# A change to a kernel

A Trainium2 kernel in raw Bass. Each change is traced through the code before it is run; then its result is given, and at the end why.

## The inputs

From the reference program:

~~~python
kernel_name = 'mk_flamingo_gated_d2_seqx_r8_8f299c'
~~~

The reference program's inputs, by name, type and shape:

~~~text
x: float32 [8, 128, 256]
ctx_2048: float32 [8, 128, 256]
g_xattn: float32 [2]
g_ffn: float32 [2]
L0_xattn_gamma: float32 []
L0_ffn_gate_w: float32 [256, 768]
L0_ffn_up_w: float32 [256, 768]
L0_ffn_down_w: float32 [768, 256]
L0_ffn_gate_scale: float32 [768]
L0_ffn_up_scale: float32 [768]
L0_ffn_down_scale: float32 [256]
L1_xattn_Wq: float32 [256, 256]
L1_xattn_bq: float32 [256]
L1_xattn_Wkv: float32 [256, 512]
L1_xattn_bkv: float32 [512]
L1_xattn_Wp: float32 [256, 256]
L1_xattn_bp: float32 [256]
L1_ffn_Wr: float32 [256, 12]
L1_ffn_br: float32 [12]
L1_ffn_w1: float32 [12, 256, 640]
L1_ffn_b1: float32 [12, 640]
L1_ffn_w2: float32 [12, 640, 256]
L1_ffn_b2: float32 [12, 256]
L1_ffn_Wp1: float32 [256, 128]
L1_ffn_bp1: float32 [128]
L1_ffn_Wp2: float32 [128, 1]
L1_ffn_bp2: float32 [1]
~~~

## The kernel

This version passes the check below. Parts that the changes do not touch are left out, as marked.

~~~python
from contextlib import ExitStack
import concourse.bass as bass
from concourse import mybir
F32 = mybir.dt.float32
F16 = mybir.dt.float16
BF16 = mybir.dt.bfloat16
F8 = mybir.dt.float8e4
I32 = mybir.dt.int32
U32 = mybir.dt.uint32
ALU = mybir.AluOpType
ACT = mybir.ActivationFunctionType
AX = mybir.AxisListType
P = 128
MAGIC = 12582912.0
UP = 256.0
UP2 = UP * UP
HUP = 64.0
OFF16 = 1024.0
EPS = 1e-5
def flamingo_gated_two_layers(
    nc, x, ctx, g_xattn, g_ffn, gamma, gate_w, up_w, down_w, gate_scale, up_scale, down_scale,
    Wq, bq, Wkv, bkv, Wp, bp, Wr, br, w1, b1, w2, b2, Wp1, bp1, Wp2, bp2, out,
):
    NB, S, D = x.shape
    KC = D // P
    T = NB * S
    F = gate_w.shape[1]
    FT = F // P
    HA = 8
    NJ = HA // 2
    H = 16
    HD = D // H
    NPAIR = H // 2
    E, _, I = w1.shape
    IT = I // P
    TOPK = 3
    assert S == P and T == 1024 and D == 256
    C_B1, C_GS, C_US = 0, E * IT, E * IT + FT
    C_BV = C_US + FT
    C_BP1 = C_BV + KC
    NV = C_BP1 + 1
    with ExitStack() as stack:
        def sb(name, shape, dt=F32):
            return stack.enter_context(nc.sbuf_tensor(name, shape, dt))
        def view(region, offset, shape, dt=F32):
            n = 1
            for size in shape[1:]:
                n *= size
            per = 2 if dt in (F16, BF16) else 1 if dt == F8 else 4
            flat = region[:, offset // 4:(offset + n * per) // 4]
            flat = flat if dt == F32 else flat.bitcast(dt)
            names = " ".join(f"d{i}" for i in range(len(shape) - 1))
            return flat.rearrange(f"p ({names}) -> p {names}", **{f"d{i}": v for i, v in enumerate(shape[1:])})
        def sem(name):
            return stack.enter_context(nc.semaphore(name))
        slot = [stack.enter_context(nc.psum_tensor(f"slot{i}", [P, 1024], F32)) for i in range(2)]
        tbank = [stack.enter_context(nc.psum_tensor(f"tbank{i}", [P, 512], F32)) for i in range(2)]
        obank = stack.enter_context(nc.psum_tensor("obank", [P, 512], F32))
        mbank = stack.enter_context(nc.psum_tensor("mbank", [P, 512], F32))
# ... lines 60 to 90 left out
        WQ, WK, WV, WP = (slice(i * D, (i + 1) * D) for i in range(4))
        NF = 2 * KC * F + FT * D
# ... lines 93 to 110 left out
        ones_half = sb("ones_half", [P, 2, 32])
# ... lines 112 to 129 left out
        vout = sb("vout", [P, KC])
# ... lines 131 to 144 left out
        vT = sb("vT", [P, KC, 2, P])
        msb = sb("msb", [P, 2, P])
        mT = sb("mT", [P, 2 * P], BF16)
        pA = view(stage, 0, [P, NJ, 2, KC, D])
        rz = sb("rz", [P, D])
        uz = sb("uz", [P, D])
        xh = sb("xh", [P, KC, P], F16)
# ... lines 152 to 170 left out
        NE = 2
        NP = 4
# ... lines 173 to 177 left out
        oh = sb("oh", [P, KC, P], F16)
        ol = sb("ol", [P, KC, P], F16)
# ... lines 180 to 205 left out
        WB = KC * I * 2
# ... lines 207 to 210 left out
        TW = 512
        NTH = T // TW
# ... lines 213 to 247 left out
        xn_ready = [sem(f"xn_ready{i}") for i in range(4)]
        turned = {k: sem(f"turned_{k}") for k in ("ffn", "q", "out", "moe")}
        high_ready = {k: sem(f"high_ready_{k}") for k in ("ffn", "q", "out", "moe")}
        low_ready = {k: sem(f"low_ready_{k}") for k in ("ffn", "q", "out", "moe")}
        ctx_copied = sem("ctx_copied")
        ctx_turned = sem("ctx_turned")
        vT_ready = sem("vT_ready")
        qk_split = sem("qk_split")
        q_high_masked = sem("q_high_masked")
        q_low_masked = sem("q_low_masked")
        smax_filled = sem("smax_filled")
        max_ready = sem("max_ready")
        max_turned = sem("max_turned")
        mT_ready = sem("mT_ready")
        sexp_filled = sem("sexp_filled")
        pA_ready = sem("pA_ready")
        uz_filled = sem("uz_filled")
        uz_read = sem("uz_read")
        ffn_filled = sem("ffn_filled")
        tanh_ready = sem("tanh_ready")
        fuse_ready = sem("fuse_ready")
        down_filled = sem("down_filled")
        down_read = sem("down_read")
        q_read = sem("q_read")
        q_filled = sem("q_filled")
        q_stacked = sem("q_stacked")
        q_turned = sem("q_turned")
        qT_ready = sem("qT_ready")
        qsc_ready = sem("qsc_ready")
        att_filled = sem("att_filled")
# ... lines 278 to 309 left out
        stored = sem("stored")
        pool_waited = sem("pool_waited")
        act_waited = sem("act_waited")
        bias_placed = sem("bias_placed")
        Y_CREDIT = 2 * NB
        HF_BUFS = 4
        BY_DVE = (7, 15)
        NU = 2 * NJ
        FU = FT // 2
        EARLY = {4: ("smax", 1), 5: ("smax", 3), 6: ("smax", 5), 7: ("smax", 7),
                 9: ("sexp", 1), 10: ("sexp", 3), 11: ("sexp", 5), 12: ("sexp", 7)}
        LATE = {0: ("ffn", 0), 1: ("ffn", 1), 2: ("ffn", 2),
                3: ("smax", 0), 4: ("smax", 2), 5: ("smax", 4), 6: ("smax", 6),
                8: ("sexp", 0), 9: ("sexp", 2), 10: ("sexp", 4), 11: ("sexp", 6)}
        def unit(table, s, has_a, has_b):
            kind, k = table.get(s, (None, 0))
            return (kind, k) if (kind == "ffn" and has_b or kind in ("smax", "sexp") and has_a) else (None, 0)
        def moved(b, h):
            if h in BY_DVE:
                return pT_by_dve, len(BY_DVE) * b + sorted(BY_DVE).index(h) + 1
            rest = [i for i in range(H) if i not in BY_DVE]
            return pT_by_act, len(rest) * b + rest.index(h) + 1
        mb16 = mbank[:, :].bitcast(BF16).rearrange("p (c t) -> p c t", t=P)
        th16 = [t[:, :].bitcast(F16).rearrange("p (c t) -> p c t", t=P) for t in tbank]
        tb16 = [t[:, :].bitcast(BF16).rearrange("p (c t) -> p c t", t=P) for t in tbank]
        pbank, xbank = tbank
        pb16 = th16[0]
        sb16 = [t[:, :].bitcast(BF16).rearrange("p (n c t) -> p n c t", n=2, t=P) for t in slot]
        NSMALL = 18
        NCONST = 5
        block = stack.enter_context(nc.Block())
        @block.sync
        def _(sp):
            sp.dma_start(cs[:, :, :], ctx.rearrange("b s d -> s b d")).then_inc(in_x, 16)
            sp.dma_start(xs[:, :, :], x.rearrange("b s d -> s b d")).then_inc(in_x, 16)
            vec = lambda a, n: a.rearrange("(t p) -> t p", p=P) if n else a
            small = [
                (rows[C_B1:C_B1 + E * IT, :], b1.rearrange("e (t p) -> (e t) p", p=P)),
# ... lines 348 to 377 left out
            def load_expert(e, par):
                sp.dma_start(w1f[par][:, :, :],
                             w1[e, :, :].rearrange("(k p) n -> p k n", p=P)).then_inc(in_w[par], 16)
                sp.dma_start(w2f[par][:, :, :],
                             w2[e, :, :].rearrange("(t p) n -> p t n", p=P)).then_inc(in_w[par], 16)
# ... lines 383 to 396 left out
        def _(pool):
            def sync(ins):
                ins.then_inc(consts_pool, 1)
                sync.n += 1
                pool.wait_ge(consts_pool, sync.n)
# ... lines 402 to 409 left out
            def root(n, k):
                pool.wait_ge(var_ready[k], n + 1)
                nc.gpsimd.tensor_tensor(rstd[:, k:k + 1], ve[:, k:k + 1], neg_half[:, 0:1],
                                        ALU.pow).then_inc(rstd_ready[k], 1)
            def mask_q(n, u, dst, src, done):
                if u == 0:
                    pool.wait_ge(qk_split, n + 1)
                    pool.sem_inc(pool_waited, 1)
                nc.gpsimd.tensor_scalar(dst[:, u, :], src[:, :], hmask[:, u:u + 1], 0.0, ALU.mult,
                                        ALU.add).then_inc(done, 1)
            def round_probs(b, h):
                pool.wait_ge(exp_ready, H * b + h + 1)
                pool.sem_inc(pool_waited, 1)
                nc.gpsimd.tensor_scalar(p16[:, h % NP, :], ex[:, h % NE, :], 255.0, OFF16,
                                        ALU.mult, ALU.add).then_inc(p_rounded, 1)
            def body(b, first, has_a, has_b):
                for s in range(H):
                    if s == 0:
                        pool.wait_ge(qsc_ready, b + 1)
                    pool.wait_ge(negmax_ready, H * b + s + 1)
                    nc.gpsimd.tensor_tensor(nb[:, s:s + 1], nmx[:, s:s + 1], qsc[:, s:s + 1],
                                            ALU.mult).then_inc(bias_ready, 1)
                    if s >= 1:
                        round_probs(b, s - 1)
                    elif not first:
                        round_probs(b - 1, H - 1)
                    if s == 0 and has_a:
                        root(b + 2, 0)
                    if s in (2, 3) and has_a:
                        for u in range((s - 2) * HA // 2, (s - 1) * HA // 2):
                            mask_q(b + 2, u, qmh, qh, q_high_masked)
                    if s in (5, 6, 7, 8) and has_a:
                        for u in range((s - 5) * 2, (s - 4) * 2):
                            mask_q(b + 2, u, qml, ql, q_low_masked)
                    if s == 4 and has_b:
                        root(b + 1, 2)
                    if s == 9 and not first:
                        root(b - 1, 3)
                    if s == 13 and has_a:
                        root(b + 2, 1)
            pool.wait_ge(consts_dve, 1)
            for n in range(2):
                root(n, 0)
                for u in range(HA):
                    mask_q(n, u, qmh, qh, q_high_masked)
                for u in range(HA):
                    mask_q(n, u, qml, ql, q_low_masked)
                root(n, 1)
# ... lines 458 to 479 left out
        def _(pe):
            mm = nc.tensor.matmul
            def split_mm(dst, a, al, w, wl_, extra=()):
                n = len(a)
                last = None
                for k in range(n):
                    for lhs, rhs in ((a[k], w[k]), (a[k], wl_[k]), (al[k], w[k])):
                        first = k == 0 and lhs is a[0] and rhs is w[0]
                        last = mm(dst, lhs, rhs, start=first, stop=(k == n - 1 and lhs is al[k]))
                return last
            pe.wait_ge(consts_pool, NCONST)
            pe.wait_ge(consts_dve, 1)
            pe.wait_ge(in_small, 16 * NSMALL)
            nc.tensor.transpose(mbank[:, 0:NV], rows[0:NV, :], identf[0:NV, 0:NV]).then_inc(vecs_turned, 1)
            pe.wait_ge(in_x, 32)
            for u in range(2):
# ... lines 496 to 538 left out
            def turn(src, done):
                for k in range(KC):
                    last = nc.tensor.transpose(mbank[:, k * P:(k + 1) * P], src[:, k * P:(k + 1) * P], identf[:, :])
                last.then_inc(done, 1)
            def turn_ctx(n):
                pe.wait_ge(ctx_copied, n + 1)
                turn(csb, ctx_turned)
            def scores_max(n, u):
                pe.wait_ge(q_high_masked, HA * n + u + 1)
                if u == 0:
                    if not isinstance(n, int) or n > 0:
                        pe.wait_ge(ffn_read, FU * n)
                else:
                    pe.wait_ge(max_ready, NU * n + u)
                for t in range(2):
                    last = mm(xbank[:, t * 256:t * 256 + 256], qmh[:, u, t * P:(t + 1) * P], kh[:, :],
                              start=True, stop=True)
                last.then_inc(smax_filled, 1)
            def turn_max(n):
                pe.wait_ge(max_ready, NU * n + NU)
                pe.wait_ge(vT_ready, n + 1)
                for t in range(2):
                    last = nc.tensor.transpose(mbank[:, t * P:(t + 1) * P], msb[:, t, :], identf[:, :])
                last.then_inc(max_turned, 1)
            def scores_exp(n, u):
                j, par = u // 2, u % 2
                pe.wait_ge(q_low_masked, HA * n + u + 1)
                if u == 0:
                    pe.wait_ge(mT_ready, n + 1)
                else:
                    pe.wait_ge(pA_ready, NU * n + u)
                r = slice(32 * j, 32 * j + 32)
                for t in range(2):
                    dst = xbank[:, t * 256:t * 256 + 256]
                    key = slice(t * P, (t + 1) * P)
                    mm(dst, kh[:, key], qmh[:, u, :], start=True, stop=False)
                    mm(dst, kh[:, key], qml[:, u, :], start=False, stop=False)
                    mm(dst, kl[:, key], qmh[:, u, :], start=False, stop=False)
                    last = mm(dst, sel[r, par, :], mT[r, :], start=False, stop=True)
                last.then_inc(sexp_filled, 1)
            def values_a(n):
                for what in range(2):
                    for par in range(2):
                        for t in range(2):
                            for j in range(NJ):
                                if what == 0 and par == 0 and t == 0:
                                    pe.wait_ge(pA_ready, NU * n + 2 * j + 2)
                                lhs = vT[:, t, par, 32 * j:32 * j + 32] if what == 0 else ones_half[:, par, :]
                                last = mm(mbank[32 * j:32 * j + 32, what * D:(what + 1) * D], lhs,
                                          pA[:, j, par, t, :], start=(par == 0 and t == 0),
                                          stop=(par == 1 and t == 1))
                last.then_inc(uz_filled, 1)
            def turn_x(n, k, kind):
                pe.wait_ge(xn_ready[k], n + 1)
                turn(xn[k], turned[kind])
            def ffn_up(n, u):
                if u == 0:
                    pe.wait_ge(low_ready["ffn"], n + 1)
                else:
                    pe.wait_ge(ffn_read, FU * n + u)
                for w, base in ((wg, 0), (wu, 256)):
                    for i in range(2):
                        f = (2 * u + i) * P
                        for k in range(KC):
                            for part in (xh, xl):
                                last = mm(xbank[:, base + i * P:base + (i + 1) * P], w[:, k, f:f + P], part[:, k, :],
                                          start=(k == 0 and part is xh), stop=(k == KC - 1 and part is xl))
                last.then_inc(ffn_filled, 1)
            def ffn_down(n):
                pe.wait_ge(fuse_ready, n + 1)
                for i in range(FT):
                    for part in (fh, fl):
                        last = mm(mbank[:, 0:D], part[:, i, :], wd[:, i, :],
                                  start=(i == 0 and part is fh), stop=(i == FT - 1 and part is fl))
                last.then_inc(down_filled, 1)
            def queries(n):
                pe.wait_ge(low_ready["q"], n + 1)
                split_mm(mbank[:, 0:D], [xqh[:, k, :] for k in range(KC)], [xql[:, k, :] for k in range(KC)],
                         [wah[:, k, WQ] for k in range(KC)], [wal[:, k, WQ] for k in range(KC)]).then_inc(q_filled, 1)
            def turn_q(n, half):
                if half == 0:
                    pe.wait_ge(q_stacked, n + 1)
                for c in range(half * NPAIR // 2, (half + 1) * NPAIR // 2):
                    last = nc.tensor.transpose(mb16[:, c, :],
                                               qst[:, 2 * c:2 * c + 2, :].rearrange("p a b -> p (a b)"), identb[:, :])
                last.then_inc(q_turned, 1)
            def scores(b, s, first):
                if s % (H // 2) == 0:
                    pe.wait_ge(qT_ready, 2 * b + s // (H // 2) + 1)
                if s >= 2:
                    pe.wait_ge(exp_ready, H * b + s - 1)
                elif not first:
                    pe.wait_ge(exp_ready, H * (b - 1) + H + s - 1)
                for t in range(2):
                    last = mm(slot[s % 2][:, t * 512:(t + 1) * 512], qT[:, s // 2, s % 2, :],
                              kT[:, s // 2, t * 512:(t + 1) * 512], start=True, stop=True)
                last.then_inc(att_filled, 1)
            def turn_probs(b, h, first):
                pe.wait_ge(p_rounded, H * b + h + 1)
                if h >= 1:
                    pe.wait_ge(*moved(b, h - 1))
                elif not first:
                    pe.wait_ge(*moved(b - 1, H - 1))
                for c in range(NB):
                    last = nc.tensor.transpose(pb16[:, c, :], p16[:, h % NP, c * P:(c + 1) * P], identh[:, :])
                last.then_inc(p_turned, 1)
            def values_c(b, h, first):
                pe.wait_ge(*moved(b, h))
                if h == 0 and not first:
                    pe.wait_ge(o_normed, b)
                for c in range(NB):
                    last = mm(obank[:, h * HD:(h + 1) * HD], pT[:, h % 2, c, :],
                              vint[:, c, h * HD:(h + 1) * HD], start=(c == 0), stop=(c == NB - 1))
                last.then_inc(pv_done, 1)
            def turn_out(n):
                pe.wait_ge(o_normed, n + 1)
                turn(on, turned["out"])
            def project(n):
                pe.wait_ge(low_ready["out"], n + 1)
                split_mm(mbank[:, 0:D], [oh[:, k, :] for k in range(KC)], [ol[:, k, :] for k in range(KC)],
                         [wah[:, k, WP] for k in range(KC)], [wal[:, k, WP] for k in range(KC)]).then_inc(proj_filled, 1)
            def m_use(b, s, first, has_a, has_b):
                t, n, m = b - 1, b + 1, b + 2
                if s == 0 and has_b:
                    turn_x(n, 1, "ffn")
                if s == 1:
                    if has_b:
                        pe.wait_ge(low_ready["ffn"], n + 1)
                    else:
                        pe.wait_ge(low_ready["moe"], t)
                    turn_q(b, 1)
                if s == 2 and has_a:
                    pe.wait_ge(qT_ready, 2 * b + 2)
                    turn_ctx(m)
                if s == 4 and has_b:
                    pe.wait_ge(qT_ready, 2 * b + 2)
                    if has_a:
                        pe.wait_ge(vT_ready, m + 1)
                    ffn_down(n)
                if s == 5 and not first:
                    if has_b:
                        pe.wait_ge(down_read, n + 1)
                    else:
                        pe.wait_ge(qT_ready, 2 * b + 2)
                    turn_out(t)
                if s == 6 and has_b:
                    if not first:
                        pe.wait_ge(low_ready["out"], t + 1)
                    turn_x(n, 2, "q")
                if s == 7 and has_b:
                    queries(n)
                if s == 8 and has_a:
                    pe.wait_ge(q_read, n + 1)
                    turn_max(m)
                if s == 9 and not first:
                    if has_a:
                        pe.wait_ge(mT_ready, m + 1)
                    elif has_b:
                        pe.wait_ge(q_read, n + 1)
                    project(t)
                if s == 10 and has_b:
                    if first:
                        pe.wait_ge(mT_ready, m + 1)
                    else:
                        pe.wait_ge(proj_read, t + 1)
                    turn_q(n, 0)
                if s == 11 and not first:
                    if has_b:
                        pe.wait_ge(qT_ready, 2 * n + 1)
                    turn_x(t, 3, "moe")
            def body(b, first, has_a, has_b):
                n, m, t = b + 1, b + 2, b - 1
                for s in range(H):
                    scores(b, s, first)
                    m_use(b, s, first, has_a, has_b)
                    extra(b, *unit(EARLY, s, has_a, has_b))
                    if s >= 3:
                        turn_probs(b, s - 3, first)
                    elif not first:
                        turn_probs(b - 1, H + s - 3, False)
                    if s >= 4:
                        values_c(b, s - 4, first)
                    elif not first:
                        values_c(b - 1, H + s - 4, False)
                    extra(b, *unit(LATE, s, has_a, has_b))
                    if s == 12 and has_a:
                        if first:
                            pe.wait_ge(qT_ready, 2 * n + 1)
                        else:
                            pe.wait_ge(low_ready["moe"], t + 1)
                        values_a(m)
            def extra(b, kind, k):
                if kind == "smax":
                    scores_max(b + 2, k)
                if kind == "sexp":
                    scores_exp(b + 2, k)
                if kind == "ffn":
                    ffn_up(b + 1, k)
            def front_a(n):
                turn_ctx(n)
                for u in range(NU):
                    scores_max(n, u)
                turn_max(n)
                for u in range(NU):
                    scores_exp(n, u)
                values_a(n)
            front_a(0)
            turn_x(0, 1, "ffn")
            for u in range(FU):
                ffn_up(0, u)
            ffn_down(0)
            turn_x(0, 2, "q")
            queries(0)
            turn_q(0, 0)
            pe.wait_ge(qT_ready, 1)
            front_a(1)
            body(0, True, True, True)
# ... lines 756 to 759 left out
            L = NB - 1
# ... lines 761 to 763 left out
            values_c(L, H - 1, False)
            turn_out(L)
            project(L)
            turn_x(L, 3, "moe")
            pe.wait_ge(low_ready["moe"], NB)
            for b in range(NB):
                tok = slice(b * P, (b + 1) * P)
                last = split_mm(mbank[:, b * E:(b + 1) * E], [th_all[:, k, tok] for k in range(KC)],
                                [tl_all[:, k, tok] for k in range(KC)], [wrh[:, k, :] for k in range(KC)],
                                [wrl[:, k, :] for k in range(KC)])
# ... lines 774 to 826 left out
            pe.wait_ge(tail_act, 1)
            mm(tbank[0][:, 0:NB], wp2b[:, :], hid[:, :], start=True, stop=True).then_inc(tail_pe, 1)
        @block.scalar
        def _(act):
# ... lines 831 to 856 left out
            act.sem_inc(h_relu, 4)
            def high(n, kind, dst):
                act.wait_ge(turned[kind], n + 1)
                fn(dst[:, :, :], mbank[:, 0:D].rearrange("p (k t) -> p k t", k=KC), ACT.Copy,
                   scale=UP).then_inc(high_ready[kind], 1)
            def place_values(n):
                act.wait_ge(ctx_turned, n + 1)
                src = mbank[:, 0:D].rearrange("p (t j a d) -> p t j a d", t=KC, j=NJ, a=2)
                for par in range(2):
                    dst = vT[:, :, par, :].rearrange("p t (j a d) -> p t j a d", j=NJ, a=2)
                    last = fn(dst[:, :, :, par, :], src[:, :, :, par, :], ACT.Copy)
                last.then_inc(vT_ready, 1)
            def negate_max(n):
                act.wait_ge(max_turned, n + 1)
                fn(mT[:, :], mbank[:, 0:2 * P], ACT.Copy, scale=-1.0).then_inc(mT_ready, 1)
            def exp_a(n, u):
                act.wait_ge(sexp_filled, NU * n + u + 1)
                fn(pA[:, u // 2, u % 2, :, :].rearrange("p t q -> p (t q)"), xbank[:, :],
                   ACT.Exp, scale=0.25 / UP2).then_inc(pA_ready, 1)
            def tanh_gate(n, u):
                act.wait_ge(ffn_filled, FU * n + u + 1)
                for i in range(2):
                    f = 2 * u + i
                    last = fn(th[:, f, :], xbank[:, i * P:(i + 1) * P], ACT.Tanh, scale=half_gs[:, f:f + 1])
                last.then_inc(tanh_ready, 1)
            def place_q(n, half):
                act.wait_ge(q_turned, 2 * n + half + 1)
                c = slice(half * NPAIR // 2, (half + 1) * NPAIR // 2)
                for par in range(2):
                    r = slice(64 * par, 64 * par + 64)
                    last = fn(qT[r, c, par, :], mb16[r, c, :], ACT.Copy)
                last.then_inc(qT_ready, 1)
            def high_out(n):
                act.wait_ge(turned["out"], n + 1)
                for k in range(KC):
                    last = fn(oh[:, k, :], mbank[:, k * P:(k + 1) * P], ACT.Identity, scale=vout[:, k:k + 1])
                last.then_inc(high_ready["out"], 1)
            def high_moe(n):
                act.wait_ge(turned["moe"], n + 1)
                act.sem_inc(act_waited, 1)
                fn(th_all[:, :, bass.ts(n, P)], mbank[:, 0:D].rearrange("p (k t) -> p k t", k=KC), ACT.Copy,
                   scale=UP).then_inc(high_ready["moe"], 1)
            def move_probs(b, h):
                if h in BY_DVE:
                    return
                act.wait_ge(p_turned, H * b + h + 1)
                fn(pT[:, h % 2, :, :].rearrange("p c t -> p (c t)"), pbank[:, :].bitcast(F16), ACT.Copy,
                   bias=-OFF16).then_inc(pT_by_act, 1)
            def exp_c(b, s):
                act.wait_ge(bias_ready, H * b + s + 1)
                fn(ex[:, s % NE, :], slot[s % 2][:, :], ACT.Exp, scale=qsc[:, s:s + 1],
                   bias=nb[:, s:s + 1], accum_out=sm[:, s:s + 1]).then_inc(exp_ready, 1)
            def extra(b, kind, k):
                if kind == "sexp":
                    exp_a(b + 2, k)
                if kind == "ffn":
                    tanh_gate(b + 1, k)
            def body(b, first, has_a, has_b):
                n, m, t = b + 1, b + 2, b - 1
                for s in range(H):
                    if s == 0 and has_b:
                        high(n, "ffn", xh)
                    if s == 1:
                        place_q(b, 1)
                    if s == 2 and has_a:
                        place_values(m)
                    if s == 5 and not first:
                        high_out(t)
                    if s == 6 and has_b:
                        high(n, "q", xqh)
                    if s == 8 and has_a:
                        negate_max(m)
                    if s == 10 and has_b:
                        place_q(n, 0)
                    if s == 11 and not first:
                        high_moe(t)
                    extra(b, *unit(EARLY, s, has_a, has_b))
                    if s >= 1:
                        exp_c(b, s - 1)
                    elif not first:
                        exp_c(b - 1, H - 1)
                    if s >= 3:
                        move_probs(b, s - 3)
                    elif not first:
                        move_probs(b - 1, H + s - 3)
                    extra(b, *unit(LATE, s, has_a, has_b))
            def front_a(n):
                place_values(n)
                negate_max(n)
                for u in range(NU):
                    exp_a(n, u)
            front_a(0)
            high(0, "ffn", xh)
            for u in range(FU):
                tanh_gate(0, u)
            high(0, "q", xqh)
            place_q(0, 0)
            front_a(1)
# ... lines 955 to 969 left out
            def expert(e, e2, par):
                act.wait_ge(bias_placed, e + 1)
                for n in range(G1):
                    i = n % IT
                    act.wait_ge(h_filled, G1 * e + n + 1)
                    act.wait_ge(h_split, G1 * e + n + 1)
                    bank = [slot[0][:, 0:512], slot[0][:, 512:1024], slot[1][:, 0:512], slot[1][:, 512:1024]][
                        (par * G1 + n) % 4]
                    fn(hf[:, (par * G1 + n) % HF_BUFS, :], bank, ACT.Relu, scale=HUP / UP2,
                       bias=b1e[par][:, i:i + 1]).then_inc(h_relu, 1)
# ... lines 980 to 988 left out
        def _(dve):
# ... lines 990 to 1025 left out
            dve.wait_ge(vecs_turned, 1)
            nc.vector.tensor_copy(vecs[:, :], mbank[:, 0:NV]).then_inc(vecs_ready, 1)
            dve.wait_ge(gates_tanh, 1)
            dve.wait_ge(vecs_ready, 1)
# ... lines 1030 to 1098 left out
            nc.vector.tensor_copy(wffn16[:, :], wffn8).then_inc(ffn_w16, 1)
            def stats(n, k):
                nc.vector.bn_stats(st6[:, :], xs[:, bass.ds(n, 1), :].rearrange("p o d -> p (o d)"))
                dve.drain()
                nc.vector.bn_aggr(mv[:, k, :], st6[:, :])
                dve.drain()
                ts(ve[:, k:k + 1], mv[:, k, 1:2], EPS, None, ALU.add).then_inc(var_ready[k], 1)
            def norm(n, k):
                dve.wait_ge(rstd_ready[k], n + 1)
                ts(xn[k][:, :], xs[:, bass.ds(n, 1), :].rearrange("p o d -> p (o d)"), mv[:, k, 0:1],
                   rstd[:, k:k + 1], ALU.subtract, ALU.mult).then_inc(xn_ready[k], 1)
            def low(n, kind, dst, high, scale=None):
                dve.wait_ge(high_ready[kind], n + 1)
                for k in range(KC):
                    last = stt(out=dst[:, k, :], in0=mbank[:, k * P:(k + 1) * P],
                               scalar=UP if scale is None else scale[:, k:k + 1], in1=high[:, k, :],
                               op0=ALU.mult, op1=ALU.subtract)
                last.then_inc(low_ready[kind], 1)
            def split_qk(n):
                nc.vector.tensor_copy(csb[:, :], cs[:, n, :]).then_inc(ctx_copied, 1)
                norm(n, 0)
                dve.drain()
                ts(kh[:, :], csb[:, :], UP, None, ALU.mult)
                ts(qh[:, :], xn[0][:, :], UP, None, ALU.mult)
                dve.drain()
                stt(out=kl[:, :], in0=csb[:, :], scalar=UP, in1=kh[:, :], op0=ALU.mult, op1=ALU.subtract)
                last = stt(out=ql[:, :], in0=xn[0][:, :], scalar=UP, in1=qh[:, :], op0=ALU.mult, op1=ALU.subtract)
                last.then_inc(qk_split, 1)
            def max_a(n, u):
                dve.wait_ge(smax_filled, NU * n + u + 1)
                c = 32 * (u // 2) + u % 2
                nc.vector.reduce_max(msb[:, :, c:c + 1].rearrange("p t a -> p (t a)"),
                                     xbank[:, :].rearrange("p (t l) -> p t l", t=2), AX.X).then_inc(max_ready, 1)
            def add_a(n):
                dve.wait_ge(uz_filled, n + 1)
                nc.vector.reciprocal(rz[:, :], mbank[:, D:2 * D])
                dve.drain()
                tt(uz[:, :], mbank[:, 0:D], rz[:, :], ALU.mult).then_inc(uz_read, 1)
                dve.wait_ge(uz_read, n + 1)
                stt(out=xs[:, n, :], in0=uz[:, :], scalar=gate_a[:, :], in1=xs[:, n, :], op0=ALU.mult, op1=ALU.add)
                dve.drain()
            def fuse(n, u):
                part = slice(2 * u, 2 * u + 2)
                dve.wait_ge(tanh_ready, FU * n + u + 1)
                stt(out=fa[:, part, :].rearrange("p f t -> p (f t)"),
                    in0=th[:, part, :].rearrange("p f t -> p (f t)"), scalar=1.0, in1=xbank[:, 0:256],
                    op0=ALU.add, op1=ALU.mult)
                dve.drain()
                for i in range(2):
                    f = 2 * u + i
                    last = stt(out=fa[:, f, :], in0=fa[:, f, :], scalar=fuse_sc[:, f:f + 1],
                               in1=xbank[:, 256 + i * P:256 + (i + 1) * P], op0=ALU.mult, op1=ALU.mult)
                last.then_inc(ffn_read, 1)
            def split_fused(n):
                dve.wait_ge(ffn_read, FU * n + FU)
                nc.vector.tensor_copy(fh[:, :, :], fa[:, :, :])
                dve.drain()
                tt(fl[:, :, :], fa[:, :, :], fh[:, :, :], ALU.subtract).then_inc(fuse_ready, 1)
            def add_ffn(n):
                dve.wait_ge(down_filled, n + 1)
                tt(yb[:, :], mbank[:, 0:D], dsb[:, :], ALU.mult).then_inc(down_read, 1)
                dve.wait_ge(down_read, n + 1)
                tt(xs[:, n, :], xs[:, n, :], yb[:, :], ALU.add)
                dve.drain()
            def quantise_q(n):
                dve.wait_ge(q_filled, n + 1)
                stt(out=qf[:, :], in0=mbank[:, 0:D], scalar=1.0 / UP2, in1=bqb[:, :], op0=ALU.mult,
                    op1=ALU.add).then_inc(q_read, 1)
                dve.wait_ge(q_read, n + 1)
                q3 = qf[:, :].rearrange("p (h d) -> p h d", d=HD)
                nc.vector.tensor_reduce(qam[:, :], q3, op=ALU.max, axis=AX.X, apply_absolute_value=True)
                dve.drain()
                ts(qsn[:, :], qam[:, :], 0.25 / 127.0, 1e-8, ALU.mult, ALU.max)
                dve.drain()
                nc.vector.reciprocal(qrs[:, :], qsn[:, :])
                dve.drain()
                tt(q3, q3, qrs[:, :].unsqueeze(2).to_broadcast([P, H, HD]), ALU.mult)
                dve.drain()
                ts(qf[:, :], qf[:, :], 0.25, MAGIC, ALU.mult, ALU.add)
                dve.drain()
                for part in range(3):
                    last = ts(qst[:, :, part * HD:(part + 1) * HD], q3, MAGIC, None, ALU.subtract)
                last.then_inc(q_stacked, 1)
            def max_c(b, s):
                dve.wait_ge(att_filled, H * b + s + 1)
                nc.vector.tensor_reduce(nmx[:, s:s + 1], slot[s % 2][:, :], op=ALU.max,
                                        axis=AX.X, negate=True).then_inc(negmax_ready, 1)
            def move_probs(b, h):
                if h not in BY_DVE:
                    return
                dve.wait_ge(p_turned, H * b + h + 1)
                ts(pT[:, h % 2, :, :].rearrange("p c t -> p (c t)"), pbank[:, :].bitcast(F16),
                   -OFF16, None, ALU.add).then_inc(pT_by_dve, 1)
            def norm_out(n):
                dve.wait_ge(pv_done, H * n + H)
                tt(on[:, :].rearrange("p (h d) -> p h d", d=HD), obank[:, 0:D].rearrange("p (h d) -> p h d", d=HD),
                   rsm[:, :].unsqueeze(2).to_broadcast([P, H, HD]), ALU.mult).then_inc(o_normed, 1)
            def add_out(n):
                dve.wait_ge(proj_filled, n + 1)
                stt(out=yb[:, :], in0=mbank[:, 0:D], scalar=gate_c[:, :], in1=bpb[:, :], op0=ALU.mult,
                    op1=ALU.add).then_inc(proj_read, 1)
                dve.wait_ge(proj_read, n + 1)
                tt(xs[:, n, :], xs[:, n, :], yb[:, :], ALU.add)
                dve.drain()
            def low_moe(n):
                dve.wait_ge(high_ready["moe"], n + 1)
                tok = bass.ts(n, P)
                stt(out=tl_all[:, :, tok], in0=mbank[:, 0:D].rearrange("p (k t) -> p k t", k=KC), scalar=UP,
                    in1=th_all[:, :, tok], op0=ALU.mult, op1=ALU.subtract).then_inc(low_ready["moe"], 1)
            def take_scales(b):
                if not isinstance(b, int) or b > 0:
                    dve.wait_ge(exp_ready, H * b)
                    nc.vector.reciprocal(rsm[:, :], sm[:, :])
                    dve.drain()
                nc.vector.tensor_copy(qsc[:, :], qsn[:, :]).then_inc(qsc_ready, 1)
            def extra(b, kind, k):
                if kind == "smax":
                    max_a(b + 2, k)
            def body(b, first, has_a, has_b):
                n, m, t = b + 1, b + 2, b - 1
                for s in range(H):
                    if s == 4 and not first:
                        norm_out(t)
                    max_c(b, s)
                    if s == 0:
                        take_scales(b)
                    extra(b, *unit(EARLY, s, has_a, has_b))
                    if s >= 3:
                        move_probs(b, s - 3)
                    elif not first:
                        move_probs(b - 1, H + s - 3)
                    if 1 <= s <= FU and has_b:
                        fuse(n, s - 1)
                    if s == FU and has_b:
                        split_fused(n)
                    if s == 0 and has_b:
                        low(n, "ffn", xl, xh)
                    if s == 0 and has_a:
                        stats(m, 0)
                    if s == 1 and has_a:
                        split_qk(m)
                    if s == 4 and has_b:
                        add_ffn(n)
                        stats(n, 2)
                    if s == 5 and has_b:
                        norm(n, 2)
                    if s == 5 and not first:
                        low(t, "out", ol, oh, vout)
                    if s == 6 and has_b:
                        low(n, "q", xql, xqh)
                    if s == 7 and has_b:
                        quantise_q(n)
                    if s == 9 and not first:
                        add_out(t)
                        stats(t, 3)
                    if s == 10 and not first:
                        norm(t, 3)
                    if s == 11 and not first:
                        low_moe(t)
                    if s == 13 and has_a:
                        add_a(m)
                        stats(m, 1)
                    if s == 14 and has_a:
                        norm(m, 1)
                    extra(b, *unit(LATE, s, has_a, has_b))
            def front_a(n):
                stats(n, 0)
                split_qk(n)
                for u in range(NU):
                    max_a(n, u)
                add_a(n)
                stats(n, 1)
                norm(n, 1)
            front_a(0)
            low(0, "ffn", xl, xh)
            for u in range(FU):
                fuse(0, u)
            split_fused(0)
            add_ffn(0)
            stats(0, 2)
            norm(0, 2)
            low(0, "q", xql, xqh)
            quantise_q(0)
            front_a(1)
# ... lines 1283 to 1289 left out
            dve.wait_ge(exp_ready, H * NB)
            nc.vector.reciprocal(rsm[:, :], sm[:, :])
            dve.drain()
            norm_out(NB - 1)
            low(NB - 1, "out", ol, oh, vout)
            add_out(NB - 1)
            stats(NB - 1, 3)
            norm(NB - 1, 3)
            low_moe(NB - 1)
            dve.wait_ge(logits_filled, 1)
            for b in range(NB):
                last = tt(lg[:, b, :], mbank[:, b * E:(b + 1) * E], brs[:, :], ALU.add)
            dve.drain()
            ts(lg[:, :, :], lg[:, :, :], 1.0 / UP2, None, ALU.mult)
# ... lines 1304 to 1401 left out
_INS = ["x", "ctx_2048", "g_xattn", "g_ffn", "L0_xattn_gamma", "L0_ffn_gate_w", "L0_ffn_up_w", "L0_ffn_down_w",
# ... lines 1403 to 1405 left out
_OUTS = [((8, 128, 256), "float32")]
def kernel(**inputs):
# ... lines 1408 to 1413 left out
    for name in _INS:
# ... lines 1415 to 1418 left out
        args.append(nc.dram_tensor(f"in_{name}_dram", a.shape, _mybir.dt.from_np(a.dtype), kind="ExternalInput").ap())
    for i, (shape, dtype) in enumerate(_OUTS):
        dt = _mybir.dt.from_np(_np.dtype(dtype))
        args.append(nc.dram_tensor(f"out_{i}_dram", shape, dt, kind="ExternalOutput").ap())
# ... lines 1423 to 1426 left out
~~~

## The check

Each version is built for the chip and then run in the instruction-level simulator with its race detector on. The run must end, and the outputs must be finite and agree with the reference within bounds. A version can fail by a data race, a semaphore race, a deadlock, NaN or inf, wrong values, a read of memory that it has not written, or a refusal by the build. The simulator fills memory that was never written with NaN and refuses most reads of bytes that still belong to an earlier tile. The race detector takes semaphore waits and drains, with what follows from them, as order. Queue order serves between TensorE's matmuls and transposes, except in the row-tile case below; on another engine it does not order a compute instruction's write after an earlier compute instruction's read, whatever the distance. It also counts as data races, when nothing orders them, two engines on one PSUM bank and 32-partition quadrant, reads included; two matmuls from different row tiles of one tiling mode into one bank and quadrant; and two Pool instructions in which different Q7 cores both read or both write the same 16 partitions, the cores being counted from each operand's start partition. A wait on an engine's compute instruction covers its earlier compute instructions. Most reads of SBUF or PSUM bytes last written under another tensor's name are refused, padding included.

## Change 1, to the kernel above

~~~diff
--- before.py
+++ after.py
@@ -261,6 +261,7 @@
         mT_ready = sem("mT_ready")
         sexp_filled = sem("sexp_filled")
         pA_ready = sem("pA_ready")
+        z_filled = sem("z_filled")
         uz_filled = sem("uz_filled")
         uz_read = sem("uz_read")
         ffn_filled = sem("ffn_filled")
@@ -316,10 +317,10 @@
         BY_DVE = (7, 15)
         NU = 2 * NJ
         FU = FT // 2
-        EARLY = {4: ("smax", 1), 5: ("smax", 3), 6: ("smax", 5), 7: ("smax", 7),
+        EARLY = {1: ("ffn", 0), 2: ("ffn", 1), 3: ("ffn", 2),
+                 4: ("smax", 0), 5: ("smax", 2), 6: ("smax", 4), 7: ("smax", 6),
                  9: ("sexp", 1), 10: ("sexp", 3), 11: ("sexp", 5), 12: ("sexp", 7)}
-        LATE = {0: ("ffn", 0), 1: ("ffn", 1), 2: ("ffn", 2),
-                3: ("smax", 0), 4: ("smax", 2), 5: ("smax", 4), 6: ("smax", 6),
+        LATE = {4: ("smax", 1), 5: ("smax", 3), 6: ("smax", 5), 7: ("smax", 7),
                 8: ("sexp", 0), 9: ("sexp", 2), 10: ("sexp", 4), 11: ("sexp", 6)}
         def unit(table, s, has_a, has_b):
             kind, k = table.get(s, (None, 0))
@@ -435,17 +436,17 @@
                         round_probs(b - 1, H - 1)
                     if s == 0 and has_a:
                         root(b + 2, 0)
-                    if s in (2, 3) and has_a:
-                        for u in range((s - 2) * HA // 2, (s - 1) * HA // 2):
+                    if 2 <= s < 6 and has_a:
+                        for u in range((s - 2) * 2, (s - 1) * 2):
                             mask_q(b + 2, u, qmh, qh, q_high_masked)
-                    if s in (5, 6, 7, 8) and has_a:
-                        for u in range((s - 5) * 2, (s - 4) * 2):
+                    if 6 <= s < 10 and has_a:
+                        for u in range((s - 6) * 2, (s - 5) * 2):
                             mask_q(b + 2, u, qml, ql, q_low_masked)
-                    if s == 4 and has_b:
+                    if s == 5 and has_b:
                         root(b + 1, 2)
-                    if s == 9 and not first:
+                    if s == 10 and not first:
                         root(b - 1, 3)
-                    if s == 13 and has_a:
+                    if s == 14 and has_a:
                         root(b + 2, 1)
             pool.wait_ge(consts_dve, 1)
             for n in range(2):
@@ -576,18 +577,17 @@
                     mm(dst, kl[:, key], qmh[:, u, :], start=False, stop=False)
                     last = mm(dst, sel[r, par, :], mT[r, :], start=False, stop=True)
                 last.then_inc(sexp_filled, 1)
-            def values_a(n):
-                for what in range(2):
-                    for par in range(2):
-                        for t in range(2):
-                            for j in range(NJ):
-                                if what == 0 and par == 0 and t == 0:
-                                    pe.wait_ge(pA_ready, NU * n + 2 * j + 2)
-                                lhs = vT[:, t, par, 32 * j:32 * j + 32] if what == 0 else ones_half[:, par, :]
-                                last = mm(mbank[32 * j:32 * j + 32, what * D:(what + 1) * D], lhs,
-                                          pA[:, j, par, t, :], start=(par == 0 and t == 0),
-                                          stop=(par == 1 and t == 1))
-                last.then_inc(uz_filled, 1)
+            def columns_a(n, what):
+                bank = mbank if what else xbank
+                for par in range(2):
+                    for t in range(2):
+                        for j in range(NJ):
+                            if what == 0 and par == 0 and t == 0:
+                                pe.wait_ge(pA_ready, NU * n + 2 * j + 2)
+                            lhs = vT[:, t, par, 32 * j:32 * j + 32] if what else ones_half[:, par, :]
+                            last = mm(bank[32 * j:32 * j + 32, 0:D], lhs, pA[:, j, par, t, :],
+                                      start=(par == 0 and t == 0), stop=(par == 1 and t == 1))
+                last.then_inc(uz_filled if what else z_filled, 1)
             def turn_x(n, k, kind):
                 pe.wait_ge(xn_ready[k], n + 1)
                 turn(xn[k], turned[kind])
@@ -670,44 +670,52 @@
                 if s == 2 and has_a:
                     pe.wait_ge(qT_ready, 2 * b + 2)
                     turn_ctx(m)
-                if s == 4 and has_b:
+                if s == 4 and not first:
                     pe.wait_ge(qT_ready, 2 * b + 2)
                     if has_a:
                         pe.wait_ge(vT_ready, m + 1)
-                    ffn_down(n)
-                if s == 5 and not first:
+                    turn_out(t)
+                if s == 7 and has_b:
+                    turn_x(n, 2, "q")
+                if s == 8 and has_a:
+                    pe.wait_ge(low_ready["q"], n + 1)
+                    turn_max(m)
+                if s == 10 and not first:
                     if has_b:
-                        pe.wait_ge(down_read, n + 1)
-                    else:
-                        pe.wait_ge(qT_ready, 2 * b + 2)
-                    turn_out(t)
-                if s == 6 and has_b:
-                    if not first:
-                        pe.wait_ge(low_ready["out"], t + 1)
-                    turn_x(n, 2, "q")
-                if s == 7 and has_b:
-                    queries(n)
-                if s == 8 and has_a:
-                    pe.wait_ge(q_read, n + 1)
-                    turn_max(m)
-                if s == 9 and not first:
-                    if has_a:
-                        pe.wait_ge(mT_ready, m + 1)
-                    elif has_b:
                         pe.wait_ge(q_read, n + 1)
                     project(t)
-                if s == 10 and has_b:
+                if s == 11 and has_b:
                     if first:
-                        pe.wait_ge(mT_ready, m + 1)
+                        pe.wait_ge(q_read, n + 1)
                     else:
                         pe.wait_ge(proj_read, t + 1)
                     turn_q(n, 0)
-                if s == 11 and not first:
+                if s == 12 and not first:
                     if has_b:
                         pe.wait_ge(qT_ready, 2 * n + 1)
                     turn_x(t, 3, "moe")
+            def m_use_late(b, s, first, has_a, has_b):
+                t, n, m = b - 1, b + 1, b + 2
+                if s == 4 and has_b:
+                    if first:
+                        pe.wait_ge(qT_ready, 2 * b + 2)
+                        pe.wait_ge(vT_ready, m + 1)
+                    else:
+                        pe.wait_ge(low_ready["out"], t + 1)
+                    ffn_down(n)
+                if s == 8 and has_b:
+                    if has_a:
+                        pe.wait_ge(mT_ready, m + 1)
+                    queries(n)
+                if s == 12 and has_a:
+                    columns_a(m, 0)
+                if s == 13 and has_a:
+                    if first:
+                        pe.wait_ge(qT_ready, 2 * n + 1)
+                    else:
+                        pe.wait_ge(low_ready["moe"], t + 1)
+                    columns_a(m, 1)
             def body(b, first, has_a, has_b):
-                n, m, t = b + 1, b + 2, b - 1
                 for s in range(H):
                     scores(b, s, first)
                     m_use(b, s, first, has_a, has_b)
@@ -721,12 +729,7 @@
                     elif not first:
                         values_c(b - 1, H + s - 4, False)
                     extra(b, *unit(LATE, s, has_a, has_b))
-                    if s == 12 and has_a:
-                        if first:
-                            pe.wait_ge(qT_ready, 2 * n + 1)
-                        else:
-                            pe.wait_ge(low_ready["moe"], t + 1)
-                        values_a(m)
+                    m_use_late(b, s, first, has_a, has_b)
             def extra(b, kind, k):
                 if kind == "smax":
                     scores_max(b + 2, k)
@@ -741,7 +744,8 @@
                 turn_max(n)
                 for u in range(NU):
                     scores_exp(n, u)
-                values_a(n)
+                columns_a(n, 0)
+                columns_a(n, 1)
             front_a(0)
             turn_x(0, 1, "ffn")
             for u in range(FU):
@@ -914,32 +918,32 @@
             def body(b, first, has_a, has_b):
                 n, m, t = b + 1, b + 2, b - 1
                 for s in range(H):
-                    if s == 0 and has_b:
-                        high(n, "ffn", xh)
                     if s == 1:
                         place_q(b, 1)
                     if s == 2 and has_a:
                         place_values(m)
-                    if s == 5 and not first:
+                    if s == 4 and not first:
                         high_out(t)
-                    if s == 6 and has_b:
+                    if s == 7 and has_b:
                         high(n, "q", xqh)
                     if s == 8 and has_a:
                         negate_max(m)
-                    if s == 10 and has_b:
+                    if s == 11 and has_b:
                         place_q(n, 0)
-                    if s == 11 and not first:
+                    if s == 12 and not first:
                         high_moe(t)
                     extra(b, *unit(EARLY, s, has_a, has_b))
                     if s >= 1:
                         exp_c(b, s - 1)
                     elif not first:
                         exp_c(b - 1, H - 1)
+                    if s == 0 and has_b:
+                        high(n, "ffn", xh)
+                    extra(b, *unit(LATE, s, has_a, has_b))
                     if s >= 3:
                         move_probs(b, s - 3)
                     elif not first:
                         move_probs(b - 1, H + s - 3)
-                    extra(b, *unit(LATE, s, has_a, has_b))
             def front_a(n):
                 place_values(n)
                 negate_max(n)
@@ -1129,10 +1133,12 @@
                 c = 32 * (u // 2) + u % 2
                 nc.vector.reduce_max(msb[:, :, c:c + 1].rearrange("p t a -> p (t a)"),
                                      xbank[:, :].rearrange("p (t l) -> p t l", t=2), AX.X).then_inc(max_ready, 1)
+            def invert_sums(n):
+                dve.wait_ge(z_filled, n + 1)
+                nc.vector.reciprocal(rz[:, :], xbank[:, 0:D])
+                dve.drain()
             def add_a(n):
                 dve.wait_ge(uz_filled, n + 1)
-                nc.vector.reciprocal(rz[:, :], mbank[:, D:2 * D])
-                dve.drain()
                 tt(uz[:, :], mbank[:, 0:D], rz[:, :], ALU.mult).then_inc(uz_read, 1)
                 dve.wait_ge(uz_read, n + 1)
                 stt(out=xs[:, n, :], in0=uz[:, :], scalar=gate_a[:, :], in1=xs[:, n, :], op0=ALU.mult, op1=ALU.add)
@@ -1231,34 +1237,36 @@
                         fuse(n, s - 1)
                     if s == FU and has_b:
                         split_fused(n)
+                    if s == 0 and has_a:
+                        stats(m, 0)
                     if s == 0 and has_b:
                         low(n, "ffn", xl, xh)
-                    if s == 0 and has_a:
-                        stats(m, 0)
                     if s == 1 and has_a:
                         split_qk(m)
-                    if s == 4 and has_b:
+                    if s == 4 and not first:
+                        low(t, "out", ol, oh, vout)
+                    if s == 5 and has_b:
                         add_ffn(n)
                         stats(n, 2)
-                    if s == 5 and has_b:
+                    if s == 6 and has_b:
                         norm(n, 2)
-                    if s == 5 and not first:
-                        low(t, "out", ol, oh, vout)
-                    if s == 6 and has_b:
+                    if s == 7 and has_b:
                         low(n, "q", xql, xqh)
-                    if s == 7 and has_b:
+                    if s == 9 and has_b:
                         quantise_q(n)
-                    if s == 9 and not first:
+                    if s == 10 and not first:
                         add_out(t)
                         stats(t, 3)
-                    if s == 10 and not first:
+                    if s == 11 and not first:
                         norm(t, 3)
-                    if s == 11 and not first:
+                    if s == 12 and not first:
                         low_moe(t)
                     if s == 13 and has_a:
+                        invert_sums(m)
+                    if s == 14 and has_a:
                         add_a(m)
                         stats(m, 1)
-                    if s == 14 and has_a:
+                    if s == 15 and has_a:
                         norm(m, 1)
                     extra(b, *unit(LATE, s, has_a, has_b))
             def front_a(n):
@@ -1266,6 +1274,7 @@
                 split_qk(n)
                 for u in range(NU):
                     max_a(n, u)
+                invert_sums(n)
                 add_a(n)
                 stats(n, 1)
                 norm(n, 1)
~~~

### Trace

1. The diff, in order.
- Semaphores: `z_filled` is added.
- `EARLY`/`LATE`: ffn units 0..2 move from LATE s=0..2 to EARLY s=1..3. Even smax units go to EARLY s=4..7 and odd ones to LATE s=4..7. The sexp slots do not change. All of them use `xbank`, which is `tbank[1]`.
- Pool: the `mask_q` batches become two per step over s=2..5 (high) and s=6..9 (low). `root` calls move one step later.
- PE: `values_a` becomes `columns_a(n, what)`. With what=0 it sums `ones_half` into `xbank[.., 0:D]` and increments `z_filled`. With what=1 it sums `vT` into `mbank[.., 0:D]` and increments `uz_filled`.
- PE `m_use` is reordered, and `m_use_late` is added for `ffn_down`, `queries` and both `columns_a` calls. `front_a` calls both.
- ACT: steps shift by one, `high(n,"ffn")` goes after `exp_c`, and LATE goes before `move_probs`.
- DVE: `invert_sums` reads `xbank[:, 0:D]` into `rz`; `add_a` loses its reciprocal; steps shift.

2. Schedule, trip b=1 with first=False (n=2, m=3, t=0). Could a moved step make a cycle? At s=4 DVE runs `norm_out(0)`, which needs pv_done 16. PE issued `values_c(0,15)` at s=3. PE `turn_out` then waits `o_normed` 1, ACT `high_out` follows, and DVE `low(t,"out",...)` gives `low_ready["out"]` 1. PE's late `ffn_down(2)` waits for exactly that. This part closes.

3. Same trip, s=5 to s=8. DVE `stats(n,2)` is at s=5, and Pool `root(n,2)` at s=5 needs only negmax of s=5, which `max_c` gives earlier in that DVE step. `norm(n,2)` at s=6 feeds `turn_x(n,2,"q")` at s=7. `low(n,"q")` at s=7 frees `turn_max(m)` at s=8, and `negate_max` at s=8 frees `queries(n)`. `quantise_q` at s=9 frees `project(t)` at s=10. No wait points backwards.

4. Same trip, s=10 to s=15. `stats(t,3)` (DVE 10), `root` (Pool 10), `norm` (DVE 11), `turn_x(t,3)` (PE 12), `high_moe` (ACT 12), `low_moe` (DVE 12), `columns_a(m,1)` (PE 13), `add_a` (DVE 14), `root(m,1)` (Pool 14), `norm(m,1)` (DVE 15). Each producer stands before its consumer.

5. Masks against scores: Pool step s=2 makes high units 0 and 1, and step 5 makes 6 and 7. PE uses units 0,1 at s=4 and 6,7 at s=7. Low units 0,1 come at s=6 and sexp 0 at s=8. The counts hold.

6. The ffn units' `xbank` hand-over. `ffn_up(n,0)` overwrites what `invert_sums` read. Its wait `low_ready["ffn"], n + 1` is on a DVE instruction issued after that reciprocal: in the prologue `front_a(0)` precedes `low(0,"ffn",xl,xh)`, and in the loop s=13 of the earlier body precedes s=0. That covers it. `scores_max(n,0)` waits ffn_read FU*n, which for b=0, m=2 is FU*2, after the three units of n=1. Units u≥1 wait `max_ready`.

7. New operands. `reciprocal` with one fp32 PSUM input and an SBUF output is legal on VectorE. The partitions written are `32*j:32*j+32` for j=0..3 with 256 columns, so `xbank[:,0:256]` is fully written before `z_filled` counts. Each j is its own quadrant, and by the Trainium skill's PSUM page the written-bits are cleared per bank and quadrant, so the four open groups do not disturb one another. `rz` is written under its own name before `add_a` reads it, with a drain between. The earlier read of `rz` by `tt(uz...)` is covered by the `uz_read` wait.

8. The moved destination on the side of earlier readers. The old ones-sums went into `mbank`; they now go into `xbank`. Who reads `xbank` just before? `exp_a(n, u)` on ACT: `fn(pA[...], xbank[:, :], ACT.Exp, ...)` with `then_inc(pA_ready, 1)`, all 128 partitions and all 512 columns. So `columns_a(n,0)` must follow the eighth of these, u=7, that is pA_ready ≥ 8n+8.

9. The waits actually there: `if what == 0 and par == 0 and t == 0: pe.wait_ge(pA_ready, NU * n + 2 * j + 2)`. Run by hand for n=0 in `front_a(0)`:
- `scores_exp(0,7)` waits pA_ready ≥ 7, writes `xbank`, increments `sexp_filled` to 8.
- `columns_a(0,0)`, j=0: waits pA_ready ≥ 2, already true. It writes `xbank[0:32, 0:256]`.
- j=1: waits ≥ 4, already true, writes partitions 32..63.
- j=2: waits ≥ 6, already true, writes partitions 64..95.
- j=3: waits ≥ 8, the first wait that covers `exp_a(0,7)`.

Thus three matmuls are issued while ACT can be reading the scores of u=7, which it may start only after sexp_filled reaches 8.

10. Does anything else order them? Between `scores_exp(0,7)` and the j=0 matmul PE has no other wait. TensorE queue order puts the matmul after the scores' write, but says nothing about ACT's read. `exp_a` waits only for `sexp_filled`. For quadrants 0 to 2 of that bank, PE write and ACT read are unordered: both a write after read with no order and a bank × quadrant conflict, which the PSUM page says the chip neither arbitrates nor stalls. In the old code the same graduated wait guarded only `pA`, because the target was `mbank`.

11. The middle trip, b=1, m=3: `scores_exp(3,7)` is EARLY s=12 and `columns_a(3,0)` is late s=12. Between them stand `turn_probs(1,9)` and `values_c(1,8)`, which wait for Pool's p_rounded and `moved(1,8)`. ACT does `move_probs(1,8)` at s=11, before `exp_a(3,7)` at s=12, so these do not cover it either. The gap repeats there.

12. `columns_a(n,1)` into `mbank`: PE has by then passed the j=3 wait and, through `mT_ready` in `scores_exp`, ACT's read of `mbank`. In the loop `low_ready["moe"]`, or `qT_ready` on the first trip, covers the later `mbank` readers. This one is sound.

13. Weighing: the schedule has no cycle, and counts, operand kinds and first writes hold. The fault is the three early ones-matmuls into `xbank` against `exp_a(n,7)`. No wait orders them on any schedule, and it is met already in `front_a(0)`, before any value reaches an output. Damage to `pA` would give wrong values too, but the detector should report first. The forecast is a data race on the `xbank` PSUM bank.

Verdict before the run: it fails with a data race (chance of passing: 4 in 100).

### Result

The version failed with a data race.

~~~text
PsumBankConflict: PSUM bank conflict (core 0): Activation READ(tbank1) and the earlier PE WRITE(tbank1) both use PSUM bank 5, partitions 0-31, and nothing orders them: the earlier instruction is PE instruction #254 and engine Activation is only synchronized with PE instructions through #253.
Prior Instruction I-983 :  PE Matmult wait:S[pA_ready]>=2 out=[dt.float32@tbank1_set:[[512, 32], [1, 256]]] in=[dt.float32@stage_set:[[4608, 128], [1, 256]], dt.float32@ones_half_set:[[64, 128], [1, 32]]] start_tensor_calc=True stop_tensor_calc=False tile_size=(128, 32) tile_position=(0, 0) 
Current Instruction I-4103 : ACT Activation wait:S[sexp_filled]>=8 out=[dt.float32@stage_set+3584:[[4608, 128], [1, 512]]] in=[dt.float32@tbank1_set:[[512, 128], [1, 512]], 0, 0.000003814697265625, 0] func=ActivationFunctionType.Exp  update:S[pA_ready]++1
~~~

## Trying a fix

Step 9 found this fault: the j=0 ones-matmul of `columns_a(0, 0)`, PE #254 with `pA_ready>=2`, writes `tbank1` (`xbank`) partitions 0-31, bank 5, unordered with `exp_a(0, 7)`, which waits `sexp_filled>=8`. PE needs the full count before its first write.

~~~diff
--- before.py
+++ after.py
@@ -580,9 +580,9 @@
             def columns_a(n, what):
                 bank = mbank if what else xbank
+                if what == 0:
+                    pe.wait_ge(pA_ready, NU * n + NU)
                 for par in range(2):
                     for t in range(2):
                         for j in range(NJ):
-                            if what == 0 and par == 0 and t == 0:
-                                pe.wait_ge(pA_ready, NU * n + 2 * j + 2)
                             lhs = vT[:, t, par, 32 * j:32 * j + 32] if what else ones_half[:, par, :]
                             last = mm(bank[32 * j:32 * j + 32, 0:D], lhs, pA[:, j, par, t, :],
~~~

PE now reaches no ones-matmul before pA_ready 8n+8, so all eight `exp_a` reads precede the `xbank` writes, in the prologue and the loop. The old last wait already asked for that count. ACT's s=12 exponent depends only on work PE issues earlier, so no cycle arises. The vT half follows in queue order. What remains is a hidden fault elsewhere in the moved schedule or the left-out loop lines; the printed hand-overs of `mbank` and `xbank` hold. Chance of passing: 88 in 100.

The patched version passed the check.

The pass confirms that the full count before the first ones-matmul orders all eight exponents; the patched version was not run on a chip. It cures the fault. It gives up only the early start of j=0 to 2; the old wait with its count raised to `NU * n + NU` would serve too. "depends only on work PE issues earlier": ACT's queue before that exponent also waits for Pool's `bias_ready`. Those counts rest in turn on scores that PE issued earlier, so there is still no cycle.

## Why change 1 failed

The deciding rule is in the check and, on the Trainium skill's PSUM page: two engines on one bank and quadrant need an order, reads included. Before the change the same graduated waits stood before the `vT` sums, and were safe because the target was `mbank`, which `exp_a` does not read.

A chip could be harmed too: that page measures TensorE writes meeting ScalarE reads as `PSUM_COLLISION`, with wrong data read. This kernel on a chip: not run.

The trace in hindsight. Step 9 decided it; step 10 closed the other orders.

Step 1, "`root` calls move one step later": three of four do; `root(b + 2, 0)` stays at s=0. Also in step 1, ACT "steps shift by one": `place_q(b, 1)`, `place_values` and `negate_max` keep theirs, and `high_out` moves earlier, 5 to 4.

Step 3, `root(n,2)` "needs only negmax of s=5": it also waits for `var_ready[2]`, and `round_probs(b, 4)` before it on Pool waits for `exp_ready` 16b+5. The order still closes.

Step 6's "three units" takes FU from the table. The patched version's run bears out the no-cycle steps 2 to 5. Step 11's loop case was not reported separately.

To carry over. When a matmul's output is moved to another PSUM bank, check that its waits cover the other engines' earlier accesses to that new bank, reads and writes, per quadrant; waits graduated for an input operand may release the first matmuls too early.
